# A change to a kernel

A Trainium2 kernel in raw Bass. Each change is traced through the code before it is run; then its result is given, and at the end why.

## The inputs

From the reference program:

~~~python
kernel_name = 'mk_early_fusion_d2_tok_img1024_r4_e2e7c2'
~~~

The reference program's inputs, by name, type and shape:

~~~text
x: float32 [4, 512, 256, 4]
txt: float32 [4, 128, 256]
L0_tok_weight: float32 [256, 4]
L0_tok_weighted_sum: float32 [256, 256]
L0_attn_w_qkv: float32 [768, 256]
L0_attn_w_proj: float32 [256, 256]
L0_attn_b_proj: float32 [256]
L0_attn_rel_bias_table: float32 [32, 16]
L0_ffn_W_fc: float32 [1024, 256]
L0_ffn_W_proj: float32 [256, 1024]
L1_attn_W_in: float32 [256, 512]
L1_attn_W_x: float32 [256, 288]
L1_attn_W_dt: float32 [256, 256]
L1_attn_b_dt: float32 [256]
L1_attn_A_log: float32 [256, 16]
L1_attn_D_param: float32 [256]
L1_attn_W_out: float32 [256, 256]
L1_attn_ln_g: float32 [256]
L1_attn_ln_b: float32 [256]
L1_ffn_fast_b: float32 [16, 16]
L1_ffn_w_fc: float32 [1024, 256]
L1_ffn_w_proj: float32 [256, 1024]
L1_ffn_u: float32 [1024, 16]
L1_ffn_v: float32 [16, 256]
L1_ffn_gate: float32 []
~~~

## The kernel

This version passes the check below. Parts that the changes do not touch are left out, as marked.

~~~python
from contextlib import ExitStack, contextmanager
import concourse.bass as bass
from concourse import mybir
F32 = mybir.dt.float32
BF16 = mybir.dt.bfloat16
ALU = mybir.AluOpType
ACT = mybir.ActivationFunctionType
P = 128
B, TOK_IMG, TOK_TXT, E = 4, 512, 128, 256
L = TOK_IMG + TOK_TXT
NT = L // P
KC = E // P
ND = 4
H, DH = 16, 16
HG = 4
# ... lines 16 to 18 left out
NS = 16
DG = P // NS
RANK = 16
BUCKETS, MAXD = 32, 128
STRIP = 512
NEAR = 3 * P
BIAS_PITCH = NEAR + 3 * P
BLOCKS = 6
Q_PARTS = [0, 0, 0, 1, 1, 2]
K_PARTS = [0, 1, 2, 0, 1, 0]
MAX_ROW = BLOCKS * DH
FAR_ROW = MAX_ROW + 3
N_FAR = 3 * NT
# ... lines 32 to 40 stand in the diff
    with ExitStack() as c:
        sems = [c.enter_context(nc.semaphore(n)) for n in names]
        with nc.Block() as block:
            yield (block, *sems)
        for s in sems:
            nc.gpsimd.sem_clear(s)
        nc.all_engine_barrier()
class Chain:
    def __init__(self, eng, sem):
        self.eng, self.sem, self.n = eng, sem, 0
# ... lines 51 to 58 stand in the diff
class Norm:
    NAMES = ("var_ready", "ln_done", "guess_ready", "normed")
    def __init__(self, small, base, src, sems):
        self.src, (self.var_ready, self.ln_done, self.guess_ready, self.normed) = src, sems
        self.sums = small[:, base:base + NT * 6].rearrange("p (t s) -> p t s", t=NT)
        self.mv = small[:, base + 32:base + 32 + 2 * NT].rearrange("p (t s) -> p t s", t=NT)
        self.small, self.base = small, base
    def column(self, kind, i):
        a = self.base + 48 + 8 * ("var", "guess", "tmp", "rstd").index(kind) + i
        return self.small[:, a:a + 1]
    def mean(self, i):
# ... lines 70 to 96 stand in the diff
def program(nc, t, out):
    ctx = ExitStack()
    with ctx:
        def sb(name, shape, dt=F32):
            return ctx.enter_context(nc.sbuf_tensor(name, shape, dt))
        pair = [ctx.enter_context(nc.psum_tensor(f"pair{i}", [P, 1024], F32)) for i in range(4)]
        wqkv = sb("wqkv", [P, KC, 3 * E])
        wproj = sb("wproj", [P, KC, E])
        bproj = sb("bproj", [P, E])
        wfc = sb("wfc", [P, KC, FH])
        wpj = sb("wpj", [P, FC, E])
        win = sb("win", [P, KC, 2 * E])
        wx = sb("wx", [P, KC, E + 2 * NS])
        wxb = sb("wxb", [P, KC, P])
        wxc = sb("wxc", [P, KC, P])
        wdt = sb("wdt", [P, KC, E])
        wout = sb("wout", [P, KC, E])
        bdt = sb("bdt", [P, KC])
        dparam = sb("dparam", [P, KC])
        a_rep = sb("a_rep", [P, E // DG])
        ln_g = sb("ln_g", [P, E])
        ln_b = sb("ln_b", [P, E])
        wfc2 = sb("wfc2", [P, KC, FH])
        wpj2 = sb("wpj2", [P, FC, E])
        ident = sb("ident", [P, P])
# ... lines 122 to 127 stand in the diff
        y_tok = sb("y_tok", [P, NT, E])
        y_ft = sb("y_ft", [P, KC, L])
        small = sb("small", [P, 256])
        mparts = sb("mparts", [P, HG * NT, 3], BF16)
        arena = sb("arena", [P, ARENA])
        def area(at, shape, dt=F32, parts=P):
            n = 1
            for s in shape:
                n *= s
            words = n if dt == F32 else n // 2
            ap = arena[0:parts, at:at + words]
            if dt != F32:
                ap = ap.bitcast(dt)
            if len(shape) > 1:
                names = [f"d{i}" for i in range(len(shape))]
                ap = ap.rearrange(f"p ({' '.join(names)}) -> p {' '.join(names)}",
                                  **dict(zip(names[1:], shape[1:])))
            assert at + words <= ARENA
            return ap, at + words
# ... lines 147 to 153 left out
        dd_dram = dram("dd_dram", (2, E, 3, L), BF16)
        hid_words = FC * L
        xt, at = area(hid_words, [ND * KC, TOK_IMG])
# ... lines 157 to 166 left out
        tab, at = area(0, [H], parts=BUCKETS)
        onehot, at1 = area(at, [words], parts=BUCKETS)
        strips = arena[SP_:SP_ + H, 0:words]
        ws, _ = area(at1, [KC, E])
# ... lines 171 to 173 left out
        fbT, at = area(at_free, [RANK], parts=RANK)
        vv, at = area(at, [E], parts=RANK)
        uT, at = area(at, [FH], parts=RANK)
        gate, at = area(at, [1], parts=RANK)
        p1, at = area(at, [E], parts=RANK)
        ones, at = area(max(at, at_free + far_words), [P])
# ... lines 180 to 184 left out
        with stage(nc, "consts_in", "zeroed", "strips_full", "strips_out", "skew_out", "near_in",
# ... lines 186 to 205 left out
            def _(sp):
# ... lines 207 to 209 left out
                for n, skew in enumerate((skew_k, skew_q)):
                    src = strips[:, n * STRIP:(n + 1) * STRIP].unsqueeze(1).to_broadcast([H, P, STRIP])
                    sp.dma_start(skew, src).then_inc(skew_out, 16)
                sp.wait_ge(skew_out, 32)
                sp.wait_ge(zeroed, 1)
                for n, (skew, dst) in enumerate((
# ... lines 216 to 218 left out
                    src = bass.AP(skew.tensor, P - 1, [[STRIP - 1, P], [P * STRIP, H], [1, NEAR]])
                    sp.dma_start(dst, src).then_inc(near_in, 16)
                load_x(sp, slice(0, 1), x_in)
                sp.wait_ge(near_in, 32)
                sp.wait_ge(x_in, 16 * XL)
                sp.wait_ge(loaded, 16 * n_plain)
# ... lines 225 to 230 stand in the diff
                    for c in range(KC):
                        pool.tensor_tensor(w2[:, d * KC + c, :], ws[:, c, :], wd[:, d, :], ALU.mult)\
                            .then_inc(w2_ready, 1)
                pool.wait_ge(wx_in, 32)
                for i in range(DG):
                    for dst, a in ((wxb, E), (wxc, E + NS)):
                        pool.tensor_copy(dst[:, :, i * NS:(i + 1) * NS], wx[:, :, a:a + NS])\
                            .then_inc(padded, 1)
            @block.scalar
            def _(act):
                act.preload_act_table_set("natural_log_exp_and_others")
                for dst, src in ((wfc2[:, :, :], t["wfc2"]), (wpj2[:, :, :], t["wpj2"]),
                                 (fbT, t["fbT"]), (vv, t["v"]), (uT, t["uT"]),
                                 (gate, t["gate"].to_broadcast([RANK, 1]))):
                    act.dma_start(dst, src).then_inc(ternary_in, 16)
                act.dma_start(ws, t["ws"]).then_inc(mix_in, 16)
                act.dma_start(wd, t["wd"].unsqueeze(0).to_broadcast([P, ND, E])).then_inc(mix_in, 16)
                act.dma_start(wx[:, :, :], t["wx"]).then_inc(wx_in, 16)
                act.dma_start(a_rep[:, :], t["a_log"]).then_inc(wx_in, 16)
                for dst, src in plain:
                    act.dma_start(dst, src).then_inc(loaded, 16)
                act.wait_ge(ternary_in, 96)
                for n in range(KC + 2):
                    if n:
                        act.wait_ge(abs_used, n)
                    src = wfc2[:, n, :] if n < KC else wpj2[:, (n - KC) * 4:(n - KC) * 4 + 4, :]\
                        .rearrange("p c o -> p (c o)")
                    act.activation(wabs, src, ACT.Abs).then_inc(abs_done, 1)
                act.wait_ge(wx_in, 32)
                act.activation(a_rep[:, :], a_rep[:, :], ACT.Exp).then_inc(a_exp, 1)
# ... lines 261 to 269 left out
                act.dma_start(win[:, :, :], t["win"]).then_inc(late_in, 16)
# ... lines 271 to 274 left out
            def _(pe):
# ... lines 276 to 283 left out
                for n in range(KC):
                    pe.wait_ge(abs_done, n + 1)
# ... lines 286 to 289 left out
                for n in range(2):
                    pe.wait_ge(abs_done, KC + n + 1)
# ... lines 292 to 305 left out
            def _(dve):
# ... lines 307 to 332 left out
                for c in range(KC):
                    step(ternary(wfc2[:, c, :], scale2, upper, lower))
                    dve.wait_ge(rank_sum, c + 1)
                    step(dve.tensor_tensor(wfc2[:, c, :], wfc2[:, c, :], pair[2 + c][:, :], ALU.add))
                step(dve.tensor_scalar(scale2[:, 0:E], pair[1][:, 0:E], 1.0 / FH, 1e-5, ALU.mult, ALU.max))
# ... lines 338 to 341 left out
                                                 for x in (upper, lower))).then_inc(ternary_done, 1)
                dve.wait_ge(a_exp, 1)
                step(dve.tensor_scalar(a_rep[:, :], a_rep[:, :], -1.0, None, ALU.mult))
                dve.wait_ge(late_in, 32)
# ... lines 346 to 351 stand in the diff
            if n >= len(TURN_BANKS):
                pe.wait_ge(turned_out, n - len(TURN_BANKS) + 1)
            for c in range(KC):
                last = pe.matmul(bank(TURN_BANKS[n % len(TURN_BANKS)])[:, c * P:(c + 1) * P],
                                 src[:, i, c * P:(c + 1) * P], ident[:, :], start=True, stop=True,
                                 is_transpose=True)
            last.then_inc(turned, 1)
        def keep_turned(act, i, n, sems):
            turned, turned_out = sems
            act.wait_ge(turned, n + 1)
            act.activation(y_ft[:, :, i * P:(i + 1) * P],
                           bank(TURN_BANKS[n % len(TURN_BANKS)]).rearrange("p (c t) -> p c t", c=KC),
                           ACT.Copy).then_inc(turned_out, 1)
        def mlp_stage(w_up, w_down, consume, names=(), after_products=None,
                      after_relu=None, after_squares=None):
            hid, at = area(0, [FC, L])
            with stage(nc, "up_full", "relu_done", "squared", "down_full", "chain", *names) as \
                    (block, up_full, relu_done, squared, down_full, chain, *more):
                @block.tensor
                def _(pe):
# ... lines 372 to 379 left out
                    for i in range(NT):
                        for f in range(FC):
                            if i == 0:
                                pe.wait_ge(squared, f + 1)
# ... lines 384 to 389 left out
                def _(act):
                    for f in range(FC):
                        act.wait_ge(up_full, f + 1)
                        act.activation(hid[:, f, :], pair[f % 4][:, 0:L], ACT.Relu).then_inc(relu_done, 1)
# ... lines 394 to 396 left out
                def _(pool):
                    for f in range(FC):
                        pool.wait_ge(relu_done, f + 1)
                        pool.tensor_tensor(hid[:, f, :], hid[:, f, :], hid[:, f, :], ALU.mult)\
                            .then_inc(squared, 1)
# ... lines 402 to 404 left out
        with nc.Fori(0, B) as b:
            with stage(nc, "txt_in", "mixed", "mixed_out", "turned", "turned_out", "chain",
                       *Norm.NAMES) as \
                    (block, txt_in, mixed, mixed_out, turned, turned_out, chain, *norm_sems):
                turns = (turned, turned_out)
                norm = Norm(small, 0, h, norm_sems)
                order = [NT - 1, *range(NT - 1)]
                @block.sync
                def _(sp):
# ... lines 414 to 417 left out
                def _(pe):
                    for n, i in enumerate(order):
                        if n:
                            for c in range(ND * KC):
                                last = pe.matmul(bank(i), xt[:, c, i * P:(i + 1) * P], w2[:, c, :],
                                                 start=c == 0, stop=c == ND * KC - 1)
                            last.then_inc(mixed, 1)
                        if n >= 2:
                            pe.wait_ge(norm.normed, n - 1)
                            turn(pe, y_tok, order[n - 2], n - 2, turns)
                    for n in (NT - 2, NT - 1):
                        pe.wait_ge(norm.normed, n + 1)
                        turn(pe, y_tok, order[n], n, turns)
                @block.scalar
                def _(act):
                    for n, i in enumerate(order):
# ... lines 434 to 440 stand in the diff
                        keep_turned(act, order[n], n, turns)
                @block.vector
                def _(dve):
                    step = Chain(dve, chain)
                    for n, i in enumerate(order):
                        if n:
# ... lines 447 to 456 stand in the diff
                       *Norm.NAMES) as \
                    (block, turned, turned_out, proj_full, bias_added, chain, *norm_sems):
                turns = (turned, turned_out)
                norm = Norm(small, 0, h, norm_sems)
                @block.tensor
                def _(pe):
                    for i in range(NT):
                        turn(pe, y_tok, i, i, turns)
                    for i in range(NT):
                        pe.wait_ge(turned_out, i + 1)
                        for k in range(KC):
                            last = pe.matmul(bank(i), y_ft[:, k, i * P:(i + 1) * P], wproj[:, k, :],
                                             start=k == 0, stop=k == KC - 1)
                        last.then_inc(proj_full, 1)
                    for i in range(NT):
                        pe.wait_ge(norm.normed, i + 1)
                        turn(pe, y_tok, i, NT + i, turns)
                @block.scalar
# ... lines 475 to 486 stand in the diff
                        pool.tensor_tensor(h[:, i, :], h[:, i, :], bproj[:, :], ALU.add)\
                            .then_inc(bias_added, 1)
# ... lines 489 to 534 stand in the diff
                return pool.tensor_tensor(h[:, i, :], h[:, i, :], ci, ALU.add)
            def turn_normed(pe, more):
                y_out, pool_done, pool_chain, turned, turned_out, *norm_sems = more
                norm = Norm(small, 0, h, norm_sems)
                for n, i in enumerate(order):
                    pe.wait_ge(norm.normed, n + 1)
                    turn(pe, y_tok, i, n, (turned, turned_out))
            def take_down(act, down_full, at, more):
                y_out, pool_done, pool_chain, turned, turned_out, *norm_sems = more
                norm = Norm(small, 0, h, norm_sems)
                y = spike_areas(at)[0]
# ... lines 546 to 585 stand in the diff
                    (block, out_full, beta_added, turned, turned_out, chain, *norm_sems):
                turns = (turned, turned_out)
                inner = Norm(small, 0, res, norm_sems[:len(Norm.NAMES)])
                outer = Norm(small, 128, h, norm_sems[len(Norm.NAMES):])
                @block.tensor
                def _(pe):
                    for i in range(NT):
                        for k in range(KC):
                            last = pe.matmul(bank(i), gz[:, k, i * P:(i + 1) * P], wout[:, k, :],
                                             start=k == 0, stop=k == KC - 1)
                        last.then_inc(out_full, 1)
                    for i in range(NT):
                        pe.wait_ge(outer.normed, i + 1)
# ... lines 599 to 611 stand in the diff
                        pool.tensor_tensor(h[:, i, :], h[:, i, :], ln_b[:, :], ALU.add)\
                            .then_inc(beta_added, 1)
# ... lines 614 to 637 stand in the diff
                def _(dve):
                    for i in range(NT):
                        dve.wait_ge(down_full, i + 1)
                        dve.tensor_tensor(h[:, i, :], h[:, i, :], bank(i), ALU.add).then_inc(added, 1)
                @block.sync
                def _(sp):
# ... lines 644 to 653 left out
def attention(nc, t, area, pair, bank, wqkv, y_tok, y_ft, bias_k, bias_q, ident, neg_ident, small,
# ... lines 655 to 662 left out
    o_sb, _ = area(a3, [L])
    part, at = area(a2, [2, 3, L], BF16)
    rest, _ = area(at, [2, L])
# ... lines 666 to 688 left out
    number, order, nth, seen = {}, [], {}, {}
# ... lines 690 to 700 left out
    with stage(nc, "qk_full", "high_done", "mid_in", "mid_done", "parts_done", "parts_out0",
# ... lines 702 to 719 left out
        def _(sp):
# ... lines 721 to 725 left out
            def load(g):
# ... lines 727 to 729 left out
                for side, parts in ((0, Q_PARTS), (1, K_PARTS)):
                    for blk, prt in enumerate(parts):
                        src = qk_dram[side, g * HG * DH:(g + 1) * HG * DH, prt, :]
# ... lines 733 to 752 left out
        def _(pool):
            pool.memset(vaug[:, :, :, DH:2 * DH], 1.0).then_inc(ones_set, 1)
        @block.tensor
        def _(pe):
# ... lines 757 to 771 left out
            for e in events:
                kind, g, i = e
# ... lines 774 to 813 left out
        def _(dve):
# ... lines 815 to 822 left out
            for e in events:
                kind, g, i = e
# ... lines 825 to 849 left out
                elif kind == "keep":
                    dve.wait_ge(value_done, NT * (g + 1))
                    dve.tensor_copy(o_sb, pair[3][:, 0:L]).then_inc(kept, 1)
                elif kind == "den":
                    sums = slot(e)[:, 0:L].rearrange("p (t g r) -> p t g r", t=NT, g=HG)
                    if g:
                        dve.wait_ge(den_done, g)
                    dve.reciprocal(rden, sums[:, :, :, DH:DH + 1]).then_inc(den_ready, 1)
# ... lines 858 to 863 left out
        def _(act):
            for u in range(4):
# ... lines 866 to 868 left out
                act.activation(part[:, u % 2, 0, :], pair[u][:, 0:L], ACT.Copy).then_inc(high_done, 1)
                act.wait_ge(mid_in, u + 1)
                act.activation(part[:, u % 2, 1, :], rest[:, u % 2, :], ACT.Copy).then_inc(mid_done, 1)
            for i in range(NT):
                act.wait_ge(v_full, i + 1)
                act.activation(vaug[:, i, :, 0:DH], bank(i).rearrange("p (h r) -> p h r", h=H),
                               ACT.Copy).then_inc(v_out, 1)
            for done in parts_out:
                act.wait_ge(done, 32)
            for e in events:
                kind, g, i = e
                if kind == "turn":
                    act.wait_ge(full, number[e] + 1)
                    act.activation(stack[MAX_ROW:FAR_ROW, g % SLOTS, 0, i, :],
                                   slot(e)[MAX_ROW:FAR_ROW, 0:L], ACT.Copy).then_inc(turn_done, 1)
                elif kind == "exp":
                    n = nth[e]
                    act.wait_ge(biased, n + 1)
# ... lines 887 to 894 stand in the diff
    xs, at = area(0, [KC, L])
    gz, at = area(at, [KC, L])
    b_rep, at = area(at, [L])
    c_rep, a4 = area(at, [L])
    delta, at = area(a4, [KC, L])
    u_in, at = area(at, [KC, L])
    e_in, at = area(at, [KC, L])
    dpart, a5 = area(at, [2, 3, L], BF16)
    dstack, _ = area(a5, [KC, 2, NR, L], BF16)
# ... lines 904 to 920 stand in the diff
        stack_in = (stack_in0, stack_in1)
        kinds = [("x", 0), ("x", 1), ("raw", 0), ("raw", 1), ("u", 0), ("u", 1), ("z", 0), ("z", 1),
                 ("b", 0), ("c", 0)]
        @block.tensor
        def _(pe):
            for n, (kind, c) in enumerate(kinds):
                if n == 2:
                    pe.wait_ge(in_out, 2)
                if n == 4:
                    pe.wait_ge(in_out, 4)
                if n >= 5:
                    pe.wait_ge(in_out, n - 3)
                w = {"z": (win, E + c * P), "x": (win, c * P), "b": (wxb, 0), "c": (wxc, 0),
                     "raw": (wx, c * P), "u": (wdt, c * P)}[kind]
                src = {"z": y_ft, "x": y_ft, "u": raw}.get(kind, xs)
# ... lines 936 to 938 left out
                last.then_inc(in_full, 1)
# ... lines 940 to 949 left out
            pe.wait_ge(z_exp, KC)
            pe.wait_ge(in_out, 8)
            for n in range(groups):
# ... lines 953 to 957 left out
                matmul_wide(pe, pair[2 * n % 3], sel_rep[:, s, :], dstack[0:96, c, 0, r, :], True, True)\
# ... lines 959 to 961 left out
                matmul_wide(pe, pair[(2 * n + 1) % 3], sel_rep[:, s, :], dstack[0:96, c, 1, r, :], True,
                            True).then_inc(full, 1)
                if n % NR == NR - 1 and n >= 2 * NR - 1:
                    sum_states(n // NR - 1)
# ... lines 966 to 972 stand in the diff
                    act.activation(gz[:, c, :], src, ACT.Copy).then_inc(z_out, 1)
                    act.activation(z_e[:, c, :], src, ACT.Exp, scale=-1.0).then_inc(z_exp, 1)
                elif kind == "u":
                    act.activation(u_in[:, c, :], src, ACT.Identity, bias=bdt[:, c:c + 1])\
                       .then_inc(in_out, 1)
                    act.wait_ge(in_out, 5 + c)
                    act.activation(e_in[:, c, :], u_in[:, c, :], ACT.Abs).then_inc(abs_done, 1)
                    act.wait_ge(abs_done, c + 1)
                    act.activation(e_in[:, c, :], e_in[:, c, :], ACT.Exp, scale=-1.0).then_inc(neg_exp, 1)
# ... lines 982 to 987 stand in the diff
                if n >= 2:
                    act.wait_ge(parts_out[q], 16)
# ... lines 990 to 996 stand in the diff
                gd = c * per_chunk + r * SUB + s
                act.wait_ge(full, 2 * n + 1)
                if n >= 2:
                    act.wait_ge(scan_done, n - 1)
                act.activation(d_a[:, n % 2, :], pair[2 * n % 3][:, 0:L], ACT.Exp,
                               scale=a_rep[:, gd:gd + 1]).then_inc(da_done, 1)
        @block.vector
# ... lines 1004 to 1043 stand in the diff
                                         in1=pair[3][:, 0:L], op0=ALU.mult, op1=ALU.add).then_inc(y_kept, 1)
                dve.wait_ge(y_kept, c + 1)
                step(dve.tensor_tensor(gz[:, c, :], xs[:, c, :], gz[:, c, :], ALU.mult))
            dve.wait_ge(parts_done, 2 * KC)
            for n in range(groups):
# ... lines 1049 to 1051 left out
                dve.tensor_tensor(d_bx[:, n % 2, :], pair[(2 * n + 1) % 3][:, 0:L], b_rep, ALU.mult)\
# ... lines 1053 to 1060 left out
                dve.tensor_tensor_scan(hs[n % NH], d_a[:, n % 2, :], d_bx[:, n % 2, :], 0.0,
                                       ALU.mult, ALU.add).then_inc(scan_done, 1)
# ... lines 1063 to 1066 left out
        def _(pool):
            for n in range(groups):
                pool.wait_ge(scan_done, n + 1)
                pool.tensor_tensor(hs[n % NH], hs[n % NH], c_rep, ALU.mult).then_inc(hc_done, 1)
        @block.sync
        def _(sp):
            for c in range(KC):
# ... lines 1074 to 1077 left out
                if c:
                    sp.wait_ge(z_done, KC)
                for q in range(2):
                    sp.wait_ge(parts_out[q], 16 * (c + 1))
                    for prt in range(3):
                        src = dd_dram[q, c * P:(c + 1) * P, prt, :]
                        sp.dma_start(dstack[32 * prt:32 * prt + 32, c, q, :, :],
                                     src.rearrange("(g f) t -> f g t", f=32)).then_inc(stack_in[c], 16)
# ... lines 1086 to 1097 left out
def constants():
# ... lines 1099 to 1115 left out
    sel_rep = np.zeros((3, 32, 4, P), np.uint16)
    sel_sum = np.zeros((P, 4, 32), np.float32)
# ... lines 1118 to 1157 left out
~~~

## The check

Each version is built for the chip and then run in the instruction-level simulator with its race detector on. The run must end, and the outputs must be finite and agree with the reference within bounds. A version can fail by a data race, a semaphore race, a deadlock, NaN or inf, wrong values, a read of memory that it has not written, or a refusal by the build. The simulator fills memory that was never written with NaN and refuses most reads of bytes that still belong to an earlier tile.

## Change 1, to the kernel above

~~~diff
--- before.py
+++ after.py
@@ -32,9 +32,9 @@
 ROWS = FAR_ROW + N_FAR
 EPS = 1e-5
 LOWEST = -3.0e38
-LOG1P = [1.0, -0.4999990463256836, 0.33330005407333374, -0.24954558908939362, 0.19678117334842682,
-         -0.15311862528324127, 0.10614264756441116, -0.057064201682806015, 0.019907161593437195,
-         -0.003256378462538123]
+LOG1P = [(1.0093577070655049, 1.1060628190751394), (-0.08225206353411255, 3.257470044899798),
+         (-1.4247362846237057, 2.7021046943689124), (-2.3216872545161626, 0.43240703465616905)]
+LOG1P_SCALE = 0.005232682994752573 ** (1 / (2 * len(LOG1P)))
 ARENA = 14784
 @contextmanager
 def stage(nc, *names):
@@ -51,8 +51,9 @@
     def note(self, ins):
         ins.then_inc(self.sem, 1)
         self.n += 1
-    def wait(self):
-        self.eng.wait_ge(self.sem, self.n)
+    def wait(self, width=1):
+        if self.n >= width:
+            self.eng.wait_ge(self.sem, self.n - width + 1)
     def __call__(self, ins):
         self.note(ins)
         self.wait()
@@ -70,27 +71,45 @@
         return self.mv[:, i, 0:1]
     def rstd(self, i):
         return self.column("rstd", i)
-    def stats(self, dve, step, i):
-        step(dve.bn_stats(self.sums[:, i, :], self.src[:, i, :]))
-        step(dve.bn_aggr(self.mv[:, i, :], self.sums[:, i, :]))
-        dve.tensor_scalar(self.column("var", i), self.mv[:, i, 1:2], EPS, None, ALU.add)\
-           .then_inc(self.var_ready, 1)
-    def guess(self, act, i, n):
-        act.wait_ge(self.var_ready, n + 1)
-        act.activation(self.column("guess", i), self.column("var", i), ACT.Ln).then_inc(self.ln_done, 1)
-        act.wait_ge(self.ln_done, n + 1)
-        act.activation(self.column("guess", i), self.column("guess", i), ACT.Exp, scale=-0.5)\
-           .then_inc(self.guess_ready, 1)
-    def refine(self, dve, step, i, n):
-        var, guess, tmp, rstd = (self.column(k, i) for k in ("var", "guess", "tmp", "rstd"))
-        dve.wait_ge(self.guess_ready, n + 1)
-        step(dve.tensor_scalar(tmp, guess, guess, var, ALU.mult, ALU.mult))
-        step(dve.tensor_scalar(tmp, tmp, -0.5, 1.5, ALU.mult, ALU.add))
-        step(dve.tensor_tensor(rstd, guess, tmp, ALU.mult))
-    def apply(self, dve, step, i, n, out):
-        self.refine(dve, step, i, n)
-        dve.tensor_scalar(out[:, i, :], self.src[:, i, :], self.mean(i), self.rstd(i),
-                          ALU.subtract, ALU.mult).then_inc(self.normed, 1)
+    def stats(self, dve, step, tiles):
+        for i in tiles:
+            step.wait(len(tiles))
+            step.note(dve.bn_stats(self.sums[:, i, :], self.src[:, i, :]))
+        for i in tiles:
+            step.wait(len(tiles))
+            step.note(dve.bn_aggr(self.mv[:, i, :], self.sums[:, i, :]))
+        for j, i in enumerate(tiles):
+            step.wait(len(tiles) - j)
+            dve.tensor_scalar(self.column("var", i), self.mv[:, i, 1:2], EPS, None, ALU.add)\
+               .then_inc(self.var_ready, 1)
+    def guess(self, act, tiles, n):
+        for j, i in enumerate(tiles):
+            act.wait_ge(self.var_ready, n + j + 1)
+            act.activation(self.column("guess", i), self.column("var", i), ACT.Ln)\
+               .then_inc(self.ln_done, 1)
+        for j, i in enumerate(tiles):
+            act.wait_ge(self.ln_done, n + j + 1)
+            act.activation(self.column("guess", i), self.column("guess", i), ACT.Exp, scale=-0.5)\
+               .then_inc(self.guess_ready, 1)
+    def refine(self, dve, step, tiles, n):
+        for j, i in enumerate(tiles):
+            var, guess, tmp = (self.column(k, i) for k in ("var", "guess", "tmp"))
+            dve.wait_ge(self.guess_ready, n + j + 1)
+            step.note(dve.tensor_scalar(tmp, guess, guess, var, ALU.mult, ALU.mult))
+        for i in tiles:
+            tmp = self.column("tmp", i)
+            step.wait(len(tiles))
+            step.note(dve.tensor_scalar(tmp, tmp, -0.5, 1.5, ALU.mult, ALU.add))
+        for i in tiles:
+            step.wait(len(tiles))
+            step.note(dve.tensor_tensor(self.rstd(i), self.column("guess", i), self.column("tmp", i),
+                                        ALU.mult))
+    def apply(self, dve, step, tiles, n, out):
+        self.refine(dve, step, tiles, n)
+        for j, i in enumerate(tiles):
+            step.wait(len(tiles) - j)
+            dve.tensor_scalar(out[:, i, :], self.src[:, i, :], self.mean(i), self.rstd(i),
+                              ALU.subtract, ALU.mult).then_inc(self.normed, 1)
 def matmul_wide(pe, out, lhsT, rhs, start, stop):
     pe.matmul(out[:, 0:512], lhsT, rhs[:, 0:512], start=start, stop=stop)
     return pe.matmul(out[:, 512:L], lhsT, rhs[:, 512:L], start=start, stop=stop)
@@ -122,6 +141,7 @@
         neg_ident = sb("neg_ident", [P, P], BF16)
         sel_rep = sb("sel_rep", [3 * 32, 4, P], BF16)
         sel_sum = sb("sel_sum", [P, 4, 32])
+        shifts = sb("shifts", [P, len(LOG1P)])
         bias_k = sb("bias_k", [P, H, NEAR])
         bias_q = sb("bias_q", [P, NEAR + H * BIAS_PITCH])
         h = sb("h", [P, NT, E])
@@ -225,6 +245,8 @@
             @block.gpsimd
             def _(pool):
                 pool.memset(ones, 1.0).then_inc(ones_set, 1)
+                for i, (a, _) in enumerate(LOG1P):
+                    pool.memset(shifts[:, i:i + 1], LOG1P_SCALE * a).then_inc(padded, 1)
                 pool.memset(bias_q[:, :], 0.0).then_inc(zeroed, 1)
                 pool.wait_ge(mix_in, 32)
                 for d in range(ND):
@@ -346,6 +368,7 @@
                 step(dve.tensor_scalar(wqkv[:, :, 0:E], wqkv[:, :, 0:E], DH ** -0.5, None, ALU.mult))
         def bank(i):
             return pair[i // 2][:, i % 2 * 512:i % 2 * 512 + E]
+        PAIRS = [tuple(range(i, min(i + 2, NT))) for i in range(0, NT, 2)]
         TURN_BANKS = (5, 6, 7)
         def turn(pe, src, i, n, sems):
             turned, turned_out = sems
@@ -434,7 +457,7 @@
                         if n:
                             act.wait_ge(mixed, i + 1)
                             act.activation(h[:, i, :], bank(i), ACT.Copy).then_inc(mixed_out, 1)
-                        norm.guess(act, i, n)
+                        norm.guess(act, [i], n)
                         if n >= 2:
                             keep_turned(act, order[n - 2], n - 2, turns)
                     for n in (NT - 2, NT - 1):
@@ -447,10 +470,10 @@
                             dve.wait_ge(mixed_out, i + 1)
                         else:
                             dve.wait_ge(txt_in, 16)
-                        norm.stats(dve, step, i)
+                        norm.stats(dve, step, [i])
                         if n:
-                            norm.apply(dve, step, order[n - 1], n - 1, y_tok)
-                    norm.apply(dve, step, order[-1], NT - 1, y_tok)
+                            norm.apply(dve, step, [order[n - 1]], n - 1, y_tok)
+                    norm.apply(dve, step, [order[-1]], NT - 1, y_tok)
             attention(nc, t, area, pair, bank, wqkv, y_tok, y_ft, bias_k, bias_q, ident, neg_ident,
                       small, mparts, qk_dram, far_dram)
             with stage(nc, "turned", "turned_out", "proj_full", "bias_added", "chain",
@@ -475,12 +498,12 @@
                 def _(act):
                     for i in range(NT):
                         keep_turned(act, i, i, turns)
-                    for i in range(NT):
-                        norm.guess(act, i, i)
-                        if i >= 2:
-                            keep_turned(act, i - 2, NT + i - 2, turns)
-                    for i in (NT - 2, NT - 1):
-                        keep_turned(act, i, NT + i, turns)
+                    norm.guess(act, PAIRS[0], 0)
+                    for g, tiles in enumerate(PAIRS):
+                        if g + 1 < len(PAIRS):
+                            norm.guess(act, PAIRS[g + 1], PAIRS[g + 1][0])
+                        for i in tiles:
+                            keep_turned(act, i, NT + i, turns)
                 @block.gpsimd
                 def _(pool):
                     for i in range(NT):
@@ -489,46 +512,52 @@
                 @block.vector
                 def _(dve):
                     step = Chain(dve, chain)
-                    for i in range(NT):
-                        dve.wait_ge(bias_added, i + 1)
-                        dve.wait_ge(proj_full, i + 1)
-                        step(dve.tensor_tensor(h[:, i, :], h[:, i, :], bank(i), ALU.add))
-                        norm.stats(dve, step, i)
-                        if i:
-                            norm.apply(dve, step, i - 1, i - 1, y_tok)
-                    norm.apply(dve, step, NT - 1, NT - 1, y_tok)
-            POOL_TILES = (1,)
-            order = [0, 2, 3, 1, 4]
+                    for g, tiles in enumerate(PAIRS):
+                        for i in tiles:
+                            dve.wait_ge(bias_added, i + 1)
+                            dve.wait_ge(proj_full, i + 1)
+                            step.note(dve.tensor_tensor(h[:, i, :], h[:, i, :], bank(i), ALU.add))
+                        norm.stats(dve, step, tiles)
+                        if g:
+                            norm.apply(dve, step, PAIRS[g - 1], PAIRS[g - 1][0], y_tok)
+                    norm.apply(dve, step, PAIRS[-1], PAIRS[-1][0], y_tok)
+            POOL_TILE = 0
+            SPIKE_PAIRS = ((1, 2), (3, 4))
+            groups = ((1, 2), (3, 4, 0))
+            order = [i for tiles in groups for i in tiles]
             def spike_areas(at):
                 y, at = area(at, [NT, E])
                 mem, at = area(at, [NT, E])
                 drive, at = area(at, [NT, E])
                 count, at = area(at, [NT, E])
                 return y, mem, drive, count
-            def spike_tile(eng, step, i, at):
-                yi, mi, di, ci = (x[:, i, :] for x in spike_areas(at))
-                step(eng.tensor_scalar(ci, yi, 1.0, None, ALU.is_gt))
-                m = yi
+            def spike_tiles(dve, step, tiles, at):
+                y, mem, drive, count = spike_areas(at)
+                def both(out, in0, scalar, in1, op0, op1, **kw):
+                    for i in tiles:
+                        step.wait(len(tiles))
+                        step.note(dve.scalar_tensor_tensor(out=out[:, i, :], in0=in0[:, i, :],
+                                                           scalar=scalar, in1=in1[:, i, :], op0=op0,
+                                                           op1=op1, **kw))
+                for i in tiles:
+                    step.note(dve.tensor_scalar(count[:, i, :], y[:, i, :], 1.0, None, ALU.is_gt))
+                m = y
                 for s in range(4):
-                    step(eng.scalar_tensor_tensor(out=di, in0=m, scalar=0.9, in1=yi,
-                                                  op0=ALU.mult, op1=ALU.add))
-                    step(eng.scalar_tensor_tensor(out=mi, in0=m, scalar=1.0, in1=di,
-                                                  op0=ALU.is_gt, op1=ALU.subtract, reverse1=True))
-                    m = mi
-                    step(eng.scalar_tensor_tensor(out=ci, in0=m, scalar=1.0, in1=ci,
-                                                  op0=ALU.is_gt, op1=ALU.add))
-                return eng.scalar_tensor_tensor(out=h[:, i, :], in0=ci, scalar=0.2,
-                                                in1=h[:, i, :], op0=ALU.mult, op1=ALU.add)
+                    both(drive, m, 0.9, y, ALU.mult, ALU.add)
+                    both(mem, m, 1.0, drive, ALU.is_gt, ALU.subtract, reverse1=True)
+                    m = mem
+                    both(count, m, 1.0, count, ALU.is_gt, ALU.add)
+                both(h, count, 0.2, h, ALU.mult, ALU.add)
             def spike_tile_pool(pool, step, i, at):
                 yi, mi, ri, ci = (x[:, i, :] for x in spike_areas(at))
-                step(pool.tensor_scalar(ri, yi, 1.0, None, ALU.is_gt))
                 step(pool.tensor_scalar(ci, yi, 1.0, None, ALU.is_gt))
-                m = yi
+                m, r = yi, ci
                 for s in range(4):
                     step(pool.tensor_scalar(mi, m, 0.9, None, ALU.mult))
                     m = mi
                     step(pool.tensor_tensor(mi, mi, yi, ALU.add))
-                    step(pool.tensor_tensor(mi, mi, ri, ALU.subtract))
+                    step(pool.tensor_tensor(mi, mi, r, ALU.subtract))
+                    r = ri
                     step(pool.tensor_scalar(ri, mi, 1.0, None, ALU.is_gt))
                     step(pool.tensor_tensor(ci, ci, ri, ALU.add))
                 step(pool.tensor_scalar(ci, ci, 0.2, None, ALU.mult))
@@ -546,40 +575,35 @@
                 for i in range(NT):
                     act.wait_ge(down_full, i + 1)
                     act.activation(y[:, i, :], bank(i), ACT.Copy).then_inc(y_out, 1)
-                    if i >= 2:
-                        norm.guess(act, order[i - 2], i - 2)
-                keep_turned(act, order[0], 0, (turned, turned_out))
-                for n in range(1, NT):
-                    if n + 2 < NT:
-                        norm.guess(act, order[n + 2], n + 2)
-                    keep_turned(act, order[n], n, (turned, turned_out))
+                norm.guess(act, groups[0], 0)
+                norm.guess(act, groups[1], len(groups[0]))
+                for n, i in enumerate(order):
+                    keep_turned(act, i, n, (turned, turned_out))
             def pool_spikes(pool, at, more):
                 y_out, pool_done, pool_chain, turned, turned_out, *norm_sems = more
                 step = Chain(pool, pool_chain)
-                for i in POOL_TILES:
-                    pool.wait_ge(y_out, i + 1)
-                    spike_tile_pool(pool, step, i, at).then_inc(pool_done, 1)
+                pool.wait_ge(y_out, POOL_TILE + 1)
+                spike_tile_pool(pool, step, POOL_TILE, at).then_inc(pool_done, 1)
             def spikes(block, down_full, chain, at, more):
                 y_out, pool_done, pool_chain, turned, turned_out, *norm_sems = more
                 norm = Norm(small, 0, h, norm_sems)
                 @block.vector
                 def _(dve):
                     step = Chain(dve, chain)
-                    for n, i in enumerate(order):
-                        if i in POOL_TILES:
-                            dve.wait_ge(pool_done, POOL_TILES.index(i) + 1)
-                        else:
-                            dve.wait_ge(y_out, i + 1)
-                            step(spike_tile(dve, step, i, at))
-                        norm.stats(dve, step, i)
-                        if n:
-                            norm.apply(dve, step, order[n - 1], n - 1, y_tok)
-                    norm.apply(dve, step, order[-1], NT - 1, y_tok)
+                    for g, tiles in enumerate(SPIKE_PAIRS):
+                        dve.wait_ge(y_out, tiles[-1] + 1)
+                        spike_tiles(dve, step, tiles, at)
+                        if g:
+                            dve.wait_ge(pool_done, 1)
+                            step.wait()
+                        norm.stats(dve, step, groups[g])
+                    norm.apply(dve, step, groups[0], 0, y_tok)
+                    norm.apply(dve, step, groups[1], len(groups[0]), y_tok)
             mlp_stage(wfc, wpj, spikes,
                       ("y_out", "pool_done", "pool_chain", "turned", "turned_out", *Norm.NAMES),
                       turn_normed, take_down, pool_spikes)
-            gz, a4 = state_space(nc, area, pair, win, wx, wxb, wxc, wdt, bdt, dparam, a_rep, sel_rep,
-                                 sel_sum, y_ft, dd_dram)
+            gz, a4 = state_space(nc, area, pair, win, wx, wxb, wxc, wdt, bdt, dparam, a_rep, shifts,
+                                 sel_rep, sel_sum, y_ft, dd_dram)
             res, at = area(a4, [NT, E])
             with stage(nc, "out_full", "beta_added", "turned", "turned_out", "chain",
                        *Norm.NAMES, *(n + "2" for n in Norm.NAMES)) as \
@@ -599,13 +623,14 @@
                         turn(pe, y_tok, i, i, turns)
                 @block.scalar
                 def _(act):
-                    for n in range(NT + 2):
-                        if n < NT:
-                            inner.guess(act, n, n)
-                        if 1 <= n <= NT:
-                            outer.guess(act, n - 1, n - 1)
+                    for n in range(len(PAIRS) + 2):
+                        if n < len(PAIRS):
+                            inner.guess(act, PAIRS[n], PAIRS[n][0])
+                        if 1 <= n <= len(PAIRS):
+                            outer.guess(act, PAIRS[n - 1], PAIRS[n - 1][0])
                         if n >= 2:
-                            keep_turned(act, n - 2, n - 2, turns)
+                            for i in PAIRS[n - 2]:
+                                keep_turned(act, i, i, turns)
                 @block.gpsimd
                 def _(pool):
                     for i in range(NT):
@@ -614,24 +639,29 @@
                 @block.vector
                 def _(dve):
                     step = Chain(dve, chain)
-                    for n in range(NT + 2):
-                        if n < NT:
-                            dve.wait_ge(out_full, n + 1)
-                            step(dve.tensor_tensor(res[:, n, :], y_tok[:, n, :], bank(n), ALU.add))
-                            inner.stats(dve, step, n)
-                        if 1 <= n <= NT:
-                            i = n - 1
-                            inner.refine(dve, step, i, i)
-                            step(dve.scalar_tensor_tensor(out=res[:, i, :], in0=res[:, i, :],
-                                                          scalar=inner.mean(i), in1=ln_g[:, :],
-                                                          op0=ALU.subtract, op1=ALU.mult))
-                            dve.wait_ge(beta_added, i + 1)
-                            step(dve.scalar_tensor_tensor(out=h[:, i, :], in0=res[:, i, :],
-                                                          scalar=inner.rstd(i), in1=h[:, i, :],
-                                                          op0=ALU.mult, op1=ALU.add))
-                            outer.stats(dve, step, i)
+                    for n in range(len(PAIRS) + 2):
+                        if n < len(PAIRS):
+                            for i in PAIRS[n]:
+                                dve.wait_ge(out_full, i + 1)
+                                step.note(dve.tensor_tensor(res[:, i, :], y_tok[:, i, :], bank(i),
+                                                            ALU.add))
+                            inner.stats(dve, step, PAIRS[n])
+                        if 1 <= n <= len(PAIRS):
+                            tiles = PAIRS[n - 1]
+                            inner.refine(dve, step, tiles, tiles[0])
+                            for i in tiles:
+                                step.note(dve.scalar_tensor_tensor(
+                                    out=res[:, i, :], in0=res[:, i, :], scalar=inner.mean(i),
+                                    in1=ln_g[:, :], op0=ALU.subtract, op1=ALU.mult))
+                            for i in tiles:
+                                dve.wait_ge(beta_added, i + 1)
+                                step.wait(len(tiles))
+                                step.note(dve.scalar_tensor_tensor(
+                                    out=h[:, i, :], in0=res[:, i, :], scalar=inner.rstd(i),
+                                    in1=h[:, i, :], op0=ALU.mult, op1=ALU.add))
+                            outer.stats(dve, step, tiles)
                         if n >= 2:
-                            outer.apply(dve, step, n - 2, n - 2, y_tok)
+                            outer.apply(dve, step, PAIRS[n - 2], PAIRS[n - 2][0], y_tok)
             def finish(block, down_full, chain, at, more):
                 added, stored, x_in, w2_in = more
                 @block.vector
@@ -887,8 +917,8 @@
                     if n >= NP:
                         act.wait_ge(value_done, (n - NP) // HG + 1)
                     act.activation(probs[:, n % NP, :], slot(e)[:, 0:L], ACT.Exp).then_inc(exp_done, 1)
-def state_space(nc, area, pair, win, wx, wxb, wxc, wdt, bdt, dparam, a_rep, sel_rep, sel_sum, y_ft,
-                dd_dram):
+def state_space(nc, area, pair, win, wx, wxb, wxc, wdt, bdt, dparam, a_rep, shifts, sel_rep,
+                sel_sum, y_ft, dd_dram):
     NR, SUB = P // 32, 32 // DG
     per_chunk = NR * SUB
     groups = KC * per_chunk
@@ -904,17 +934,19 @@
     raw = delta
     z_e, z_at = area(a5 + 2 * NR * L // 2, [KC, L])
     z_one, _ = area(z_at, [KC, L])
+    sq, _ = area(a5, [len(LOG1P), L])
+    squares = [[sq[:, i, :] for i in range(4)], [y_ft[:, 0, :], y_ft[:, 1, :], b_rep, c_rep]]
     d_a, at = area(a4, [2, L])
     d_bx, at = area(at, [2, L])
     h0, at = area(at, [2, L])
     h1, _ = area(at, [3, L])
     hs = [h0[:, 0, :], h0[:, 1, :], y_ft[:, 0, :], y_ft[:, 1, :], h1[:, 0, :], h1[:, 1, :], h1[:, 2, :]]
     NH = len(hs)
-    with stage(nc, "in_full", "z_out", "z_exp", "in_out", "z_done", "abs_done", "neg_exp",
+    with stage(nc, "in_full", "z_out", "z_exp", "in_out", "z_one_done", "z_ln", "z_inv", "squared", "z_done", "abs_done", "neg_exp",
                "d_full", "high_done", "rest_done", "mid_done", "parts_done", "parts_out0",
                "parts_out1", "stack_in0", "stack_in1", "full", "da_done", "dbx_done", "scan_done",
                "hc_done", "y_done", "y_kept", "chain") as \
-            (block, in_full, z_out, z_exp, in_out, z_done, abs_done, neg_exp, d_full,
+            (block, in_full, z_out, z_exp, in_out, z_one_done, z_ln, z_inv, squared, z_done, abs_done, neg_exp, d_full,
              high_done, rest_done, mid_done, parts_done, parts_out0, parts_out1, stack_in0,
              stack_in1, full, da_done, dbx_done, scan_done, hc_done, y_done, y_kept, chain):
         parts_out = (parts_out0, parts_out1)
@@ -966,7 +998,8 @@
             sum_states(groups // NR - 1)
         @block.scalar
         def _(act):
-            for n, (kind, c) in enumerate(kinds):
+            def take(kind, c):
+                n = kinds.index((kind, c))
                 act.wait_ge(in_full, n + 1)
                 src = pair[n % 4][:, 0:L]
                 if kind == "z":
@@ -982,6 +1015,22 @@
                 else:
                     dst = {"x": xs[:, c, :], "b": b_rep, "c": c_rep, "raw": raw[:, c, :]}[kind]
                     act.activation(dst, src, ACT.Copy).then_inc(in_out, 1)
+            def take_squares(c):
+                act.wait_ge(neg_exp, c + 1)
+                for i in range(len(LOG1P)):
+                    act.activation(squares[c][i], e_in[:, c, :], ACT.Square, scale=LOG1P_SCALE,
+                                   bias=shifts[:, i:i + 1]).then_inc(squared, 1)
+            for c in range(KC):
+                take("x", c)
+            for c in range(KC):
+                take("raw", c)
+            take("u", 0)
+            take_squares(0)
+            take("u", 1)
+            for c in range(KC):
+                take("z", c)
+            act.wait_ge(in_full, 8)
+            take_squares(1)
             for n in range(2 * KC):
                 c, q = n // 2, n % 2
                 act.wait_ge(d_full, n + 1)
@@ -990,7 +1039,15 @@
                 src = (delta, u_in)[q][:, c, :]
                 act.activation(dpart[:, q, 0, :], src, ACT.Copy).then_inc(high_done, 1)
                 act.wait_ge(rest_done, n + 1)
-                act.activation(dpart[:, q, 1, :], (e_in if c else y_ft)[:, q, :], ACT.Copy).then_inc(mid_done, 1)
+                act.activation(dpart[:, q, 1, :], (e_in if c else sq)[:, q, :], ACT.Copy).then_inc(mid_done, 1)
+                if n == 1:
+                    for z in range(KC):
+                        act.wait_ge(z_one_done, z + 1)
+                        act.activation(z_e[:, z, :], z_one[:, z, :], ACT.Ln).then_inc(z_ln, 1)
+                        act.wait_ge(z_ln, z + 1)
+                        act.activation(z_e[:, z, :], z_e[:, z, :], ACT.Exp, scale=-1.0).then_inc(z_inv, 1)
+            take("b", 0)
+            take("c", 0)
             act.wait_ge(parts_done, 2 * KC)
             for n in range(groups):
                 c, s, r = n // per_chunk, n // NR % SUB, n % NR
@@ -1004,40 +1061,45 @@
         def _(dve):
             step = Chain(dve, chain)
             def silu_z(c):
-                dve.wait_ge(z_exp, c + 1)
-                step(dve.tensor_scalar(z_one[:, c, :], z_e[:, c, :], 1.0, None, ALU.add))
-                step(dve.reciprocal(z_e[:, c, :], z_one[:, c, :]))
-                dve.wait_ge(z_out, c + 1)
-                dve.tensor_tensor(gz[:, c, :], gz[:, c, :], z_e[:, c, :], ALU.mult).then_inc(z_done, 1)
+                dve.wait_ge(z_inv, c + 1)
+                step(dve.tensor_tensor(z_one[:, c, :], z_one[:, c, :], z_e[:, c, :], ALU.mult))
+                step(dve.scalar_tensor_tensor(out=z_one[:, c, :], in0=z_one[:, c, :], scalar=2.0,
+                                              in1=z_e[:, c, :], op0=ALU.subtract, op1=ALU.mult))
+                dve.scalar_tensor_tensor(out=gz[:, c, :], in0=z_one[:, c, :], scalar=-1.0,
+                                         in1=gz[:, c, :], op0=ALU.mult, op1=ALU.mult).then_inc(z_done, 1)
             for c in range(KC):
                 dve.wait_ge(neg_exp, c + 1)
                 if not c:
                     dve.wait_ge(in_full, 6)
-                step(dve.tensor_scalar(delta[:, c, :], e_in[:, c, :], LOG1P[-1], None, ALU.mult))
-                for coef in LOG1P[-2::-1]:
-                    step(dve.scalar_tensor_tensor(out=delta[:, c, :], in0=delta[:, c, :], scalar=coef,
-                                                  in1=e_in[:, c, :], op0=ALU.add, op1=ALU.mult))
+                for i, (_, extra) in enumerate(LOG1P):
+                    dve.wait_ge(squared, len(LOG1P) * c + i + 1)
+                    step(dve.scalar_tensor_tensor(out=delta[:, c, :], in0=squares[c][i],
+                                                  scalar=LOG1P_SCALE ** 2 * extra,
+                                                  in1=delta[:, c, :] if i else e_in[:, c, :],
+                                                  op0=ALU.add, op1=ALU.mult))
                 dve.scalar_tensor_tensor(out=delta[:, c, :], in0=u_in[:, c, :], scalar=0.0,
                                          in1=delta[:, c, :], op0=ALU.max, op1=ALU.add).then_inc(d_full, 1)
                 dve.wait_ge(d_full, 2 * c + 1)
                 dve.tensor_tensor(u_in[:, c, :], delta[:, c, :], xs[:, c, :], ALU.mult).then_inc(d_full, 1)
+                if not c:
+                    for z in range(KC):
+                        dve.wait_ge(z_exp, z + 1)
+                        dve.tensor_scalar(z_one[:, z, :], z_e[:, z, :], 1e30, 1.0, ALU.min, ALU.add)\
+                           .then_inc(z_one_done, 1)
                 for q in range(2):
                     n = 2 * c + q
                     dve.wait_ge(high_done, n + 1)
-                    if not c:
-                        dve.wait_ge(in_full, 8)
-                    rest = e_in[:, q, :] if c else y_ft[:, q, :]
+                    rest = e_in[:, q, :] if c else sq[:, q, :]
                     dve.tensor_tensor(rest, (delta, u_in)[q][:, c, :], dpart[:, q, 0, :], ALU.subtract)\
                        .then_inc(rest_done, 1)
                 for q in range(2):
                     n = 2 * c + q
                     dve.wait_ge(mid_done, n + 1)
-                    rest = e_in[:, q, :] if c else y_ft[:, q, :]
+                    rest = e_in[:, q, :] if c else sq[:, q, :]
                     dve.tensor_tensor(dpart[:, q, 2, :], rest, dpart[:, q, 1, :], ALU.subtract)\
                        .then_inc(parts_done, 1)
-                if not c:
-                    for z in range(KC):
-                        silu_z(z)
+            for c in range(KC):
+                silu_z(c)
             def keep_sums(c):
                 dve.wait_ge(y_done, SUB * (c + 1))
                 dve.scalar_tensor_tensor(out=xs[:, c, :], in0=xs[:, c, :], scalar=dparam[:, c:c + 1],
~~~

### Trace

1. Hunks in order.
- `LOG1P` becomes four (shift, extra) pairs plus `LOG1P_SCALE`.
- `Chain.wait` gains `width`.
- `Norm` methods take a list of tiles (semaphores var_ready, ln_done, guess_ready, normed, chain).
- New SBUF tensor `shifts` [128,4], filled by four Pool memsets that increment `padded`.
- `PAIRS` = (0,1),(2,3),(4).
- The mix stage passes single-tile lists; the projection stage works by pairs.
- The spike stage: DVE takes (1,2) and (3,4), Pool takes tile 0, norm groups are (1,2),(3,4,0), and the Pool sequence is shortened.
- The final stage is paired on `res`, `h`, `y_tok`.
- `state_space`: `sq`, `squares`, four new semaphores, a new ACT order, new softplus and silu.

2. Constants. Does the product give log1p? LOG1P_SCALE is 0.0052327^(1/8), about 0.5186. Square gives s²(x+a)², and DVE adds s²·extra and multiplies, so the result is s^8·x·Π((x+a)²+extra), with s^8 = 0.0052327. At x→0 the factors are 2.1249, 3.2642, 4.7320, 5.8226, with product 191.11; times 0.0052327 it is 1.0000. At x=1: 5.1436·4.0997·2.8825·2.1793 = 132.47, which gives 0.6931 = ln 2. The fit holds.

3. `shifts`. The memsets run in the setup stage and the first read is in `state_space`, with stage exits between them (`nc.all_engine_barrier()`). Four increments are added to `padded` ahead of the wxb/wxc copies. Would a waiter on `padded` pass four copies early? No printed line waits on it, and wxb/wxc are read only in `state_space`. Left-out lines could hold a wait; this stays a small residue. `shifts` itself is 16 bytes per partition.

4. `Chain.wait(width)` in pairs. Projection, first pair: two adds give n=2. `stats`: wait(2) waits 1, so add 0 is done; n=3; the next waits 2, so add 1 is done; n=4. Aggregates wait 3 and 4, n=6. The var ops wait 5 (j=0) and 6 (j=1). Each needs exactly its own aggregate. Tile (4,) uses width 1. In `refine`, two tmp notes then wait(2) hits the same tile's predecessor; `apply` with `len(tiles)-j` waits n-1 then n, which are the two rstd writes. `var` is read in `refine` without a chain note, but `guess_ready` follows `var_ready` through ACT.

5. Does one semaphore with several increments in flight stay meaningful? The Trainium skill's PSUM page calls the ScalarE/VectorE queues strict FIFO. The counting needs in-order completion as well. The passing kernel shows the checker's view: PE overwrites pair[2] and pair[3] after `pe.wait_ge(z_exp, KC)` alone, although the z Copy with `z_out` also reads those banks. An increment from a later ACT instruction is taken there to cover the earlier one.

6. Projection handshakes. ACT: guess (0,1); guess (2,3); keep 0,1; guess 4; keep 2,3; keep 4. DVE: stats P0, stats P1, apply P0, stats P2, apply P1, apply P2. Each guess needs stats that precede any apply depending on it. PE turn n=8 needs turned_out 6, given by the keep of tile 0. No cycle. The turn banks 5 to 7 are apart from banks 0 to 4.

7. Spikes, group (1,2): `wait_ge(y_out, 3)`, two compares, then each `both` waits n-1 before tile 1 and, after that note, the count of tile 2's predecessor. So drive, mem and count each follow their own tile's last op. The formula `drive - (m>1)` is unchanged. Group 1: y_out 5, pool_done 1, a full `step.wait()`, then stats with three tiles: the third aggregate waits for the third bn_stats, and the var ops use widths 3,2,1. Without that full wait, width 3 would leave tile 3's h write one short; `step.wait()` closes it. Pool: `r = ci` is read at s=0 before ci changes, then `r = ri`, written in the same trip. Old and new values agree.

8. Spike order: normed arrives as 1,2,3,4,0, and PE turns `order` = [1,2,3,4,0]. ACT waits var_ready 1,2 then 3,4,5 before keeping anything; DVE does both stats before any apply, so there is no deadlock.

9. Final stage. DVE n=1: stats P1, refine P0, then res0, res1 notes, and h writes at wait(2): the last four notes are rstd0, rstd1, res0, res1, so n-1 covers rstd0, rstd1, res0; the next covers res1. Single tile 4: rstd, res, wait n. Is the unwaited res op safe? It reads res and mean, already waited for by bn_stats and var. ACT n=2 keeps P0 after inner P2 and outer P1 guesses; DVE n=2 makes both stats before `outer.apply` P0. It closes.

10. Arena addresses in words: xs 0, gz 1280, b_rep 2560, c_rep 3200, delta 3840, u_in 5120, e_in 6400, dpart 7680, dstack 9600 to 14720. `sq` is 9600 to 12160, z_e 12160, z_one 13440 to 14720. So sq lies on dstack c=0 and z_e/z_one on dstack c=1; sq and z_e do not touch.

11. Can the load of dstack c=0, q=0 (9600 to 10880) hit sq[1], the q=1 rest? The load loop waits `parts_out[q]`; the exports of dpart stand in left-out lines 1074-1077, before the loop. The loop itself issues only loads, so an export of q=1 on this queue precedes it and needs parts_done 2, after both reads of sq. ACT's read of sq[1] ends before parts_done 2 by `mid_done`. The c=1 load waits `z_done` = 2.

12. `squares[1]` uses y_ft, b_rep, c_rep. y_ft's last matmul reader is z1, number 8: `act.wait_ge(in_full, 8)`. b_rep/c_rep are rewritten by `take("b", 0)` only after ACT waited d_full 4, past DVE's softplus reads (d_full 3). PE starts groups at in_out 8, so DVE and Pool see the final b and c. Rest for c=1 writes e_in after DVE waited squared 8, past ACT's Square reads.

13. ACT order against PE. in_out counts x 1,2, raw 3,4, u 5,6, b 7, c 8. PE b waits 5 (pair[0], u0), c waits 6 (pair[1], u1). z0 waits 3, z1 waits 4. ACT's `take` indexes in_full and pair by `kinds.index`, so moved calls keep their bank. DVE's first softplus needs in_full 6, which PE reaches from in_out 4. No cycle.

14. Silu. DVE writes z_one after z_exp, before the rests; ACT waits z_one_done at n=1, does Ln and Exp with z_ln between, and increments z_inv. DVE before that point needs high_done and mid_done, among others, but no z_inv. Values: r = 1/(1+e); (z_one·r−2)·r = −r refined; times −1 times gz. The clamp at 1e30 keeps Ln's input finite. gz was written before z_exp, covered as in step 5. The later read of gz in `keep_sums` follows y_done, which descends from later scan_done increments. Exp, Ln and the preloaded set match; the Trainium skill's ScalarE page puts exp and ln in `natural_log_exp_and_others` and cheap functions in every set as filler.

15. Weighing: no fault is met. The riskiest access is sq laid over dstack c=0, closed by parts_done through the exports and `sp.wait_ge(parts_out[q], ...)`. The residue is the unseen use of `padded` and the left-out export lines. The forecast is that the version passes.

Verdict before the run: it passes the check (chance of passing: 87 in 100).

### Result

The version passed the check.

## Why change 1 passed

A near version failed with a data race:

~~~text
RaceCondition: Single-core race (core 0)
READ(h) without proper synchronization with prior op WRITE(h) which is DVE instruction #458, but this READ is only synchronized with DVE instructions through #457.
Prior Instruction I-2830 : DVE TensorScalarPtr wait:S[chain]>=57 out=[dt.float32@h_set+768:[[1280, 128], [1, 256]]] in=[dt.float32@arena_set+9728:[[14784, 128], [1, 256]], 0.2, dt.float32@h_set+768:[[1280, 128], [1, 256]]] op0=AluOpType.mult reverse0=False op1=AluOpType.add reverse1=False apply_transpose=False is_tensor_scalar_addr=False is_scalar_tensor_tensor=True is_tensor_tensor_scan=False negate_second_output=False  update:S[chain]++1
[cut]
~~~

From that version to this one:

~~~diff
--- before.py
+++ after.py
@@ -596,4 +596,5 @@
                         if g:
                             dve.wait_ge(pool_done, 1)
+                            step.wait()
                         norm.stats(dve, step, groups[g])
                     norm.apply(dve, step, groups[0], 0, y_tok)
~~~

The easiest place to break was the start of `norm.stats(dve, step, groups[g])` for the group (3,4,0). `stats` waits with width 3, but the spike chain before it ran two tiles wide.

Each `spike_tiles` call notes 28 instructions: 2 compares plus 13 `both` calls on two tiles. The first group's stats note 4 more. The chain is therefore 32 before the second group and 60 after it. The h write of tile 3 is note 59 and that of tile 4 is note 60. With width 3, the first `bn_stats` waits only for 60 - 3 + 1 = 58, one short of tile 3's write.

The near version lacked `step.wait()`. Its message names this write: `h_set+768` is tile 3 (768/256), and `wait:S[chain]>=57` is what note 59 waits for. The reader is cut from the message; it is likely the `bn_stats` of tile 3. The added `step.wait()` waits for 60 and covers both h writes, while `dve.wait_ge(pool_done, 1)` covers tile 0.

The deciding rule is the checker's, from the message: program order on DVE does not order a read after a write. The Trainium skill's VectorE page says that AWS's compiler treats a same-engine read-after-write as needing a semaphore. The near version's behaviour on a chip was not run.

The trace in hindsight. The forecast was right. Step 7 decided it: it said that without the full wait "width 3 would leave tile 3's h write one short", which the near version's message confirms.

Step 5 is false in "after `pe.wait_ge(z_exp, KC)` alone": the next printed line is `pe.wait_ge(in_out, 8)`. Both are later ACT increments than the z Copy, so its point about in-order counting survives.

Step 3 left an unseen wait on `padded` open, and step 11 rested on left-out export lines. The pass settles both for the simulator. Step 5's left-out lines on the banks also stayed unread.

To carry over. When a chained wait is loosened to "n - width + 1", check each boundary where the group width changes: a wider group after a narrower one may wait too little for the last writes unless a full wait stands between them.
